# A change to a kernel

A Trainium2 kernel in raw Bass. Each change is traced through the code before it is run; then its result is given, and at the end why.

## The inputs

From the reference program:

~~~python
kernel_name = 'mk_xattn_ffn_d2_seqx_r4_265fa9'
~~~

The reference program's inputs, by name, type and shape:

~~~text
x: float32 [2, 1024, 256]
ctx_1024: float32 [2, 77, 256]
itok_BxS_0_511: int32 [2, 1024]
L0_xattn_Wq: float32 [256, 256]
L0_xattn_bq: float32 [256]
L0_xattn_Wk: float32 [256, 256]
L0_xattn_bk: float32 [256]
L0_xattn_Wv: float32 [256, 256]
L0_xattn_bv: float32 [256]
L0_xattn_Wo: float32 [256, 256]
L0_xattn_bo: float32 [256]
L0_ffn_gate_w: float32 [256, 8]
L0_ffn_gate_b: float32 [8]
L0_ffn_w1: float32 [8, 256, 256]
L0_ffn_b1: float32 [8, 256]
L0_ffn_w2: float32 [8, 256, 256]
L0_ffn_b2: float32 [8, 256]
L0_ffn_w3: float32 [8, 256, 256]
L0_ffn_b3: float32 [8, 256]
L1_xattn_w_kv_comp: float32 [256, 64]
L1_xattn_w_q_down: float32 [256, 96]
L1_xattn_w_q_up: float32 [96, 1024]
L1_xattn_w_q_rope: float32 [96, 1024]
L1_xattn_w_k_up: float32 [64, 1024]
L1_xattn_w_k_rope: float32 [64, 64]
L1_xattn_w_v_up: float32 [64, 1024]
L1_xattn_w_out: float32 [1024, 256]
L1_ffn_Wg: float32 [256, 8]
L1_ffn_We: float32 [8, 256, 256]
L1_ffn_be: float32 [8, 256]
~~~

## The kernel

This version passes the check below. Parts that the changes do not touch are left out, as marked.

~~~python
import numpy as np
import concourse.bass as bass
from concourse import mybir
from contextlib import ExitStack
P = 128
B = 2
S = 1024
D = 256
DK = D // P
TPB = S // P
NT = B * TPB
LK = 77
H = 16
HC = H // 2
UK = HC * LK
NJ = -(-UK // P)
HD = D // H
E = 8
# ... lines 19 to 21 left out
NL = 3
TOP = 2
NCH = (TOP * B * S + E * (P - 1)) // P
NSTR = 3
NIT = NCH // NSTR
STEPS = NL * NSTR
RING = 4
DQ = 96
DC = 64
RD = 64
NP2 = H // 2
SCALE = float(np.float32(1.0) / np.float32(np.sqrt(np.float32(2 * RD))))
# ... lines 34 to 36 left out
def rows(j):
    return min(P, UK - P * j)
def heads_of(j):
    h0 = P * j // LK
    return h0, (P * j + rows(j) - 1) // LK - h0 + 1
def v_unit(q):
    return q // (2 * NJ), q // NJ % 2, q % NJ
def bcast(ap, axis, n):
    u = ap.unsqueeze(axis)
    shape = list(u.shape)
    shape[axis] = n
    return u.broadcast_to(shape)
def build(nc, io):
# ... lines 50 to 55 left out
    with ExitStack() as st:
        def sb(name, shape, dt=F32):
            return st.enter_context(nc.sbuf_tensor(name, shape, dt))
        def sem(name):
            return st.enter_context(nc.semaphore(name))
        ps = st.enter_context(nc.psum_tensor("ps", [P, 8, 512], F32))
        x = sb("x", [P, B, TPB, D])
        ident = sb("ident", [P, P])
        stats = sb("stats", [P, 2, 6])
        st_all = sb("st_all", [P, B, TPB, 6])
        xs = sb("xs", [P, 2, D])
        mv = sb("mv", [P, B, TPB, 2])
        rstd = sb("rstd", [P, B, TPB])
        epsv = sb("epsv", [P, B, TPB])
# ... lines 70 to 86 stand in the diff
        def carve(cols):
            at[0] += cols
            return room[:, at[0] - cols:at[0]]
        wkup = carve(H * RD)[0:DC]
        wvup = carve(H * RD)[0:DC]
        wqupT = carve(NP2 * DQ).rearrange("p (q c) -> p q c", q=NP2)
        wout = carve(NP2 * D).rearrange("p (q d) -> p q d", q=NP2)
        wkvc = carve(DK * DC).rearrange("p (k c) -> p k c", k=DK)
        wkr = carve(2 * 2 * RD).rearrange("p (v r) -> p v r", v=2)[0:DC]
# ... lines 96 to 106 stand in the diff
        wq = sb("wq", [P, DK, D])
        wk = sb("wk", [P, DK, D])
        wv = sb("wv", [P, DK, D])
        wo = sb("wo", [P, DK, D])
        bq = sb("bq", [P, 2])
        bk = sb("bk", [P, 2])
# ... lines 113 to 115 left out
        vmask = sb("vmask", [P, NJ, HC])
# ... lines 117 to 120 left out
        vbd = sb("vbd", [P, B, 2, NJ, HC, VW1])
# ... lines 122 to 124 left out
        prT = sb("prT", [P, 2, NJ, P])
# ... lines 126 to 132 left out
        phase.close()
        phase = ExitStack()
# ... lines 135 to 154 left out
        chhot = sb("chhot", [P, TOP * NT, NCH])
        payload = sb("payload", [P, TOP * NT, 2, NCH])
        xng = payload[:].rearrange("p t v c -> p (t v c)")[:, 0:RING * D].rearrange("p (r d) -> p r d", r=RING)
        cmp8 = sb("cmp8", [P, NCH, E])
        ce = sb("ce", [P, NCH])
        ce_i = sb("ce_i", [P, NCH], I32)
        tok_i = sb("tok_i", [P, NCH], I32)
        wslot = sb("wslot", [P, NCH])
        wexp = sb("wexp", [P, NCH, E])
# ... lines 164 to 170 left out
        vbdT = work0[:].rearrange("p (q c) -> p q c", q=NP2)
        w_ = lambda q: work0[:, NSTR * D * q:NSTR * D * (q + 1)].rearrange("p (s d) -> p s d", s=NSTR)
        g0 = w_(0)
        hT = w_(1).rearrange("p s (k q) -> p s k q", k=DK)
        h0 = w_(2)
        y0 = w_(3)
# ... lines 177 to 193 stand in the diff
        be = sb("be", [E, D])
        lt = sb("lt", [P, 2, E])
        lmax = sb("lmax", [P, 2, E])
        lidx = sb("lidx", [P, 2, E], mybir.dt.uint32)
        lidf = sb("lidf", [P, 2, TOP])
        gt = sb("gt", [P, 2, TOP])
        gd = sb("gd", [P, 2, 2])
        goh = sb("goh", [P, 2, TOP, E])
        gates = sb("gates", [P, 2, E])
        gatesT = sb("gatesT", [E, 2, P])
        acc = sb("acc", [P, 2, D])
# ... lines 205 to 209 left out
        phase.close()
        by_k = lambda t: t.rearrange("p (k n) -> p k n", k=DK)
        S_ = lambda c: ps[:, 2 * c:2 * c + 2, 0:4 * LK].rearrange("p a (h k) -> p a h k", h=4)
        PTA = ps[:, 4, 0:3 * P].rearrange("p (j q) -> p j q", j=3)
        PTB = ps[:, 5, 0:2 * P].rearrange("p (j q) -> p j q", j=2)
# ... lines 215 to 219 left out
        x_in = [sem(f"x_in{g}") for g in range(2)]
        k_in = sem("k_in")
        v_in = sem("v_in")
        q_in = sem("q_in")
        g_in = sem("g_in")
        c_in = sem("c_in")
# ... lines 226 to 245 stand in the diff
        block = st.enter_context(nc.Block())
        def wait(eng, s, n):
            if not isinstance(n, int) or n > 0:
                eng.wait_ge(s, n)
        def tile_at(i, s):
            return s % 2, i + s // 2
        def pipeline(eng, body):
            body(-1, 1)
# ... lines 254 to 261 left out
        def live(i, s):
            return not isinstance(i, int) or 0 <= 2 * i + s < NT
        @block.sync
        def _(sp):
# ... lines 266 to 277 left out
            sp.dma_start(gw[:], io["L0_ffn_gate_w"].rearrange("(k p) e -> p k e", p=P)).then_inc(g_in, 16)
            sp.dma_start(gb[:], io["L0_ffn_gate_b"]).then_inc(g_in, 16)
            for l, n in enumerate(("L0_ffn_w1", "L0_ffn_w2", "L0_ffn_w3")):
                for k in range(DK):
                    sp.dma_start(w0[:, :, l, k, :], io[n][:, P * k:P * k + P, :].rearrange("e p o -> p e o")).then_inc(w0_in, 16)
            for dst, n in ((wkup, "L1_xattn_w_k_up"), (wvup, "L1_xattn_w_v_up"), (wqupT, "L1_xattn_w_q_up"), (trig[:], "c_trig"),
                           (seg_i[:], "itok_BxS_0_511"), (krt, "c_ktrig"), (iok[:], "c_iok")):
                sp.dma_start(dst, io[n]).then_inc(c_w, 16)
            sp.dma_start(wout, io["L1_xattn_w_out"].rearrange("(q p) n -> p q n", p=P)).then_inc(c_w, 16)
            sp.dma_start(wkvc, io["L1_xattn_w_kv_comp"].rearrange("(k p) n -> p k n", p=P)).then_inc(c_w, 16)
            sp.dma_start(wqd[:], io["L1_xattn_w_q_down"].rearrange("(k p) n -> p k n", p=P)).then_inc(c_w, 16)
            half = RD // 2
            wqr = io["L1_xattn_w_q_rope"].rearrange("c (h r) -> c h r", h=H)
            for dst, src in ((wr2[:, :, 0:RD], wqr), (wr2[:, :, RD:RD + half], wqr[:, :, half:RD]), (wr2[:, :, RD + half:], wqr[:, :, 0:half])):
                sp.dma_start(dst, src).then_inc(c_w, 16)
            for a in range(2):
                sp.dma_start(wkr[:, 0, RD * a:RD * a + RD], io["L1_xattn_w_k_rope"]).then_inc(c_w, 16)
                sp.dma_start(wkr[:, 1, RD * a:RD * a + half], io["L1_xattn_w_k_rope"][:, half:RD]).then_inc(c_w, 16)
                sp.dma_start(wkr[:, 1, RD * a + half:RD * a + RD], io["L1_xattn_w_k_rope"][:, 0:half]).then_inc(c_w, 16)
            sp.wait_ge(sA["x1_ready"], NT)
            for dst, n in ((tri, "c_tri"), (ones, "c_ones"), (iot, "c_iota"), (rev8, "c_rev8"), (tri8, "c_tri8"), (tokid, "c_tokid")):
                sp.dma_start(dst[:], io[n]).then_inc(sB["const"], 16)
            for n in range(NT):
                b, j = tile_at(0, n)
                sp.wait_ge(sB["xn_ready"], n + 1)
                sp.dma_start(io["xn_dram"][P * (TPB * b + j):P * (TPB * b + j + 1), :], xng[:, n % RING, :]).then_inc(stored[n % RING], 16)
            sp.wait_ge(sC["vw_ps"], 2 * NJ)
            sp.wait_ge(sC["kr_mul"], 3)
            for l, n in enumerate(("L0_ffn_b1", "L0_ffn_b2", "L0_ffn_b3")):
                sp.dma_start(b0[:, :, l, :], io[n].partition_broadcast(P)).then_inc(w0_in, 16)
            sp.wait_ge(sB["l_sb"], NL * NCH)
            for k in range(DK):
                sp.dma_start(by_k(we)[:, k, :].rearrange("p (e d) -> p e d", e=E), io["L1_ffn_We"][:, P * k:P * k + P, :].rearrange("e p d -> p e d")).then_inc(sD["we_in"], 16)
            sp.wait_ge(sB["x2_ready"], NT // 2)
            sp.dma_start(wg[:], io["L1_ffn_Wg"].rearrange("(k p) e -> p k e", p=P)).then_inc(sD["w_in"], 16)
            sp.dma_start(be[:], io["L1_ffn_be"]).then_inc(sD["w_in"], 16)
            sp.dma_start(iot8[:], io["c_iota"][:, 0:E]).then_inc(sD["w_in"], 16)
            for n in range(NT):
                b, j = tile_at(0, n)
                sp.wait_ge(sD["y_ready"], n + 1)
# ... lines 318 to 321 left out
        def _(pool):
# ... lines 323 to 325 left out
            pool.wait_ge(sA["aggr"], 1)
            nc.gpsimd.tensor_tensor(rstd[:], mv[:, :, :, 1], epsv[:], ALU.add).then_inc(sA["rstd"], 1)
            pool.wait_ge(sA["rstd"], 1)
            nc.gpsimd.tensor_tensor(rstd[:], rstd[:], power[:], ALU.pow).then_inc(sA["rstd"], 1)
            pool.wait_ge(v_in, 48)
            for g in range(5):
                pool.wait_ge(sA["kv_sb"], g + 2)
                for q in range(4):
                    b, c, j = v_unit(4 * g + q)
                    r = rows(j)
                    last = nc.gpsimd.tensor_tensor(vbd[0:r, b, c, j, :, 0:HD], VTMP[g][0:r, q].rearrange("p (h d) -> p h d", h=HC),
                                                   bcast(vmask[0:r, j], 2, HD), ALU.mult)
                last.then_inc(sA["vbd_ready"], 1)
            pool.wait_ge(q_in, 64)
            def body(i, u):
                if live(i, u):
                    b, j = tile_at(i, u)
                    jj = bass.ds(j, 1)
                    wait(pool, sA["xn_ready"], 2 * i + u + 1)
                    nc.gpsimd.tensor_tensor(x[:, b, jj, :].squeeze(1), x[:, b, jj, :].squeeze(1), bo[:], ALU.add).then_inc(sA["xo_ready"], 1)
            pipeline(pool, body)
            pool.wait_ge(sA["stats_kept"], NT)
            nc.gpsimd.memset(work0[:], 0.0).then_inc(sC["zero"], 1)
            pool.wait_ge(sA["aggr2"], NT)
            nc.gpsimd.tensor_tensor(rstd[:], mv[:, :, :, 1], epsv[:], ALU.add).then_inc(sB["rstd"], 1)
            pool.wait_ge(sB["rstd"], 1)
            nc.gpsimd.tensor_tensor(rstd[:], rstd[:], power[:], ALU.pow).then_inc(sB["rstd"], 1)
            pool.wait_ge(sC["kr_sb"], 1)
            for v in range(2):
                last = nc.gpsimd.tensor_tensor(kruv[:, v], kruv[:, v], bcast(krt[:, v], 1, B), ALU.mult)
                last.then_inc(sC["kr_mul"], 1)
            pool.wait_ge(sC["kr_mul"], 2)
            nc.gpsimd.tensor_tensor(kr2[:], kruv[:, 0], kruv[:, 1], ALU.add).then_inc(sC["kr_mul"], 1)
# ... lines 359 to 361 left out
            pool.wait_ge(sC["vw_ps"], 2 * NJ)
            for c in range(NCH):
                it, s = c // NSTR, c % NSTR
                if it:
                    pool.wait_ge(sB["tp_ps"], NL * NSTR * (it - 1) + s + 1)
                pool.indirect_dma_start(out=g0[:, s, :], out_offset=None, in_=io["xn_dram"],
                                        in_offset=bass.IndirectOffsetOnAxis(ap=tok_i[:, c:c + 1], axis=0)).then_inc(gathered[s], 16)
            def rstd_of(done, s):
                pool.wait_ge(done, NT)
# ... lines 371 to 376 stand in the diff
            nc.gpsimd.tensor_tensor(rstd[:], rstd[:], power[:], ALU.pow).then_inc(sC["rstd"], 1)
            def body(i, u):
                n = 2 * i + u
                def norm(m, c):
                    wait(pool, sC["rsum_done"], 2 * m + c + 1)
                    nc.gpsimd.tensor_tensor(pc[:, c], pc[:, c], bcast(psm[:, c], 2, LK), ALU.mult).then_inc(sC["norm_done"], 1)
                def sub(m, c):
                    wait(pool, sC["max_done"], 2 * m + c + 1)
                    nc.gpsimd.tensor_tensor(pc[:, c], pc[:, c], bcast(pmax[:, c], 2, LK), ALU.subtract).then_inc(sC["sub_done"], 1)
# ... lines 386 to 391 left out
                if live(i, u):
                    wait(pool, sD["we_hi"], n + 1)
                    cols = bass.ds(2 * WCOLS * i + WCOLS * u, WCOLS)
                    nc.gpsimd.tensor_tensor(we_lo[:, cols], we[:, cols], we_hi[:, cols], ALU.subtract).then_inc(sD["we_lo"], 1)
            pipeline(pool, body)
            rstd_of(sD["aggr"], sD["rstd"])
            def split_tile(i, s):
                m = 2 * i + s
                wait(pool, sD["hi"], m + 1)
                wait(pool, sD["e_ps"], 4 * m - 4)
                nc.gpsimd.tensor_tensor(xlo[:, s % 2], xnT[:, s % 2], xhi[:, s % 2], ALU.subtract).then_inc(sD["lo"], 1)
            def body(i, u):
# ... lines 404 to 406 left out
                if live(i, u):
                    wait(pool, sD["scaled"], n + 1)
                    wait(pool, sD["y_ready"], n - 1)
                    nc.gpsimd.tensor_tensor(part[:, u, 0], part[:, u, 0], part[:, u, 1], ALU.add).then_inc(sD["summed"], 1)
# ... lines 411 to 413 left out
        def _(act):
# ... lines 415 to 418 left out
            for b in range(B):
                for c in range(2):
                    last = nc.scalar.activation(vbd[:, b, c, :, :, HD], vmask[:], ACT.Copy)
            last.then_inc(sA["ones_ready"], 1)
            act.wait_ge(q_in, 64)
            def evac_xT(i, s):
                m = 2 * i + s
                wait(act, sA["xT_ps"], m + 1)
                wait(act, sA["q_ps"], m - 1)
                nc.scalar.activation(xnT[:, s % 2], XT, ACT.Copy).then_inc(sA["xT_sb"], 1)
            def evac_q(i, s):
                m = 2 * i + s
                wait(act, sA["q_ps"], m + 1)
                wait(act, sA["s_ps"], 2 * m - 2)
                for c in range(2):
                    last = nc.scalar.activation(qT[:, s % 2, c, :], QT[:, c], ACT.Identity, bias=bq[:, c:c + 1])
                last.then_inc(sA["q_ready"], 1)
            evac_xT(0, 0)
            evac_q(0, 0)
            def body(i, u):
                n = 2 * i + u
                if isinstance(i, int) and n == 0:
                    act.wait_ge(sA["vbd_ready"], 5)
                def weights(c):
                    wait(act, sA["pta_ps"], 2 * n + c + 1)
                    wait(act, sA["o_ps"], n)
                    nc.scalar.activation(prT[:, c, 0:3, :], PTA, ACT.Copy).then_inc(sA["pta_ev"], 1)
                    wait(act, sA["ptb_ps"], 2 * n + c + 1)
                    nc.scalar.activation(prT[:, c, 3, :], PTB[:, 0], ACT.Copy)
                    nc.scalar.activation(prT[0:rows(4), c, 4, :], PTB[0:rows(4), 1], ACT.Copy).then_inc(sA["ptb_ev"], 1)
                def exponentials(c):
                    wait(act, sA["sub_done"], 2 * n + 3 + c)
                    nc.scalar.activation(pr[:, c], pr[:, c], ACT.Exp).then_inc(sA["exp_done"], 1)
                if live(i, u):
                    weights(0)
                if live(i, u - 1):
                    wait(act, sA["oT_ps"], n)
                    wait(act, sA["out_ps"], n - 1)
                    nc.scalar.activation(oT[:], OT, ACT.Copy).then_inc(sA["oT_sb"], 1)
# ... lines 458 to 468 left out
            def copies(ps_sem, k, dst, src, sb_sem, scale=1.0):
                act.wait_ge(ps_sem, k)
                nc.scalar.activation(dst, src, ACT.Copy, scale=scale).then_inc(sb_sem, 1)
# ... lines 472 to 474 left out
            copies(sC["kr_ps"], 1, kruv.rearrange("p v b k -> p (v b k)"), ps[:, 3, 0:2 * B * LK], sC["kr_sb"], scale=SCALE)
            def body(i):
                for r in range(RING):
                    n = RING * i + r
                    act.wait_ge(sB["xT_ps"], n + 1)
                    wait(act, sB["lg_ps"], n - 1)
                    nc.scalar.activation(xnT[:, r % 2], ps[:, r, 0:D].rearrange("p (k q) -> p k q", k=DK), ACT.Copy).then_inc(sB["xT_sb"], 1)
# ... lines 482 to 484 left out
            for g in range(6):
                if g == 3:
                    act.wait_ge(sB["chain"], 3)
# ... lines 488 to 491 left out
                copies(sC["a_ps"], g + 1, anope[:].rearrange("p b (q a) k -> p a q b k", a=2)[:, a, q0:q0 + nh],
                       ps[0:DQ, g % 2, 0:nh * B * LK].rearrange("p (h b k) -> p h b k", h=nh, b=B), sC["a_sb"], scale=SCALE)
            act.wait_ge(sC["zero"], 1)
            for b in range(B):
                if b:
                    act.wait_ge(sC["vw_ps"], NJ)
                act.wait_ge(sC["v_ps"], 3)
                for q in range(NP2):
                    for a in range(2):
                        r = slice(RD * a, RD * a + RD)
                        last = nc.scalar.activation(vbdT[r, q, P + LK * a:P + LK * a + LK], ps[r, VBANK[q // 3], (q % 3) * B * LK + b * LK:(q % 3) * B * LK + (b + 1) * LK], ACT.Copy)
                last.then_inc(sC["v_sb"], 1)
                for m in range(NJ):
                    act.wait_ge(sC["vw_ps"], NJ * b + m + 1)
                    for a in range(2):
                        c, j = (2 * m + a) // NJ, (2 * m + a) % NJ
                        last = nc.scalar.activation(vw[0:rows(j), b, c, j, :], ps[0:rows(j), m % 2, D * a:D * a + D], ACT.Copy)
                    last.then_inc(sC["vw_sb"], 1)
            act.wait_ge(sB["ind_ps"], 1)
            for g in range(4):
                last = nc.scalar.activation(indT[:, 4 * g:4 * g + 4, :], ps[0:E, g, :].rearrange("e (t q) -> e t q", q=P), ACT.Copy)
            last.then_inc(sB["ind_sb"], 1)
            def evac(it, k):
                l, s = k // NSTR, k % NSTR
                act.wait_ge(sB["tp_ps"], STEPS * it + k + 1)
                nc.scalar.activation(hT[:, s], ps[:, s, 0:D].rearrange("p (k q) -> p k q", k=DK),
                                     ACT.Relu if l else ACT.Copy).then_inc(sB["tp_sb"], 1)
            def outputs(it, s):
                act.wait_ge(sB["l_sb"], STEPS * it + STEPS - NSTR + s + 1)
                wait(act, sB["v_ps"], NSTR * (it - 1) + s + 1)
                nc.scalar.activation(y0[:, s], h0[:, s], ACT.Relu).then_inc(sB["y_ready"], 1)
# ... lines 523 to 527 left out
                outputs(it, 0)
            chunks(0, first=True)
            chunks(1)
            with act.Fori(2, NIT) as it:
                chunks(it)
            for s in range(1, NSTR):
# ... lines 534 to 539 stand in the diff
                nc.scalar.activation(xnT[:, s % 2], ps[:, 6, 0:D].rearrange("p (k q) -> p k q", k=DK), ACT.Copy).then_inc(sC["xT_sb"], 1)
            def evac_qc(i, s):
# ... lines 542 to 548 stand in the diff
                n = 2 * i + u
# ... lines 550 to 559 stand in the diff
                if live(i, u):
                    weights(0)
                    weights(1)
                if live(i, u + 1):
                    exponentials(0)
                if live(i, u + 2):
# ... lines 566 to 569 left out
                if isinstance(i, int) and n == 0:
                    act.wait_ge(sD["we_in"], 32)
                if live(i, u):
                    cols = bass.ds(2 * WCOLS * i + WCOLS * u, WCOLS)
                    nc.scalar.activation(we_hi[:, cols], we[:, cols], ACT.Copy).then_inc(sD["we_hi"], 1)
            pipeline(act, body)
            def evac_xT(i, s):
                m = 2 * i + s
                wait(act, sD["xT_ps"], m + 1)
                wait(act, sD["lg_ps"], m - 1)
                wait(act, sD["lo"], m - 1)
                nc.scalar.activation(xnT[:, s % 2], ps[:, 4, 0:D].rearrange("p (k q) -> p k q", k=DK), ACT.Copy).then_inc(sD["xT_sb"], 1)
                wait(act, sD["xT_sb"], m + 1)
                wait(act, sD["e_ps"], 4 * m - 4)
                nc.scalar.activation(xhi[:, s % 2], xnT[:, s % 2], ACT.Copy).then_inc(sD["hi"], 1)
            evac_xT(0, 0)
            def body(i, u):
                n = 2 * i + u
                if live(i, u + 1):
                    wait(act, sD["diff"], n + 2)
                    nc.scalar.activation(gd[:, 1 - u, 1:2], gd[:, 1 - u, 0:1], ACT.Exp).then_inc(sD["exp"], 1)
                if live(i, u + 2):
                    evac_xT(i, u + 2)
                if live(i, u):
                    wait(act, sD["e_ps"], 4 * n + 4)
                    wait(act, sD["y_ready"], n - 1)
                    for a in range(EA):
                        e = E - EA + a
                        last = nc.scalar.activation(part[:, u, a], ps[:, e // 2, D * (e % 2):D * (e % 2) + D], ACT.Copy, scale=gates[:, u, e:e + 1])
                    last.then_inc(sD["scaled"], 1)
                if live(i, u + 1):
                    wait(act, sD["gT_ps"], n + 2)
                    wait(act, sD["be_ps"], n)
                    nc.scalar.activation(gatesT[:, 1 - u, :], ps[0:E, 6, 0:P], ACT.Copy).then_inc(sD["gT_sb"], 1)
            pipeline(act, body)
        @block.vector
        def _(dve):
            dve.wait_ge(sA["ctxT_ps"], 1)
            nc.vector.tensor_copy(ctxT[:], ps[:, 6, 0:DK * B * LK].rearrange("p (k b q) -> p k b q", k=DK, b=B)).then_inc(sA["ctxT_sb"], 1)
            dve.wait_ge(sA["ctxT_sb"], 1)
            for k in range(DK):
                last = nc.vector.tensor_copy(ctx_rep[:, k], bcast(ctxT[:, k], 2, HC))
            last.then_inc(sA["rep_ready"], 1)
            def normalise(i, s):
                b, j = tile_at(i, s)
                n = 2 * i + s
                wait(dve, sA["xT_ps"], n - 1)
                jj = bass.ds(j, 1)
                nc.vector.tensor_scalar(xn[:, b], x[:, b, jj, :], mv[:, b, jj, 0:1], rstd[:, b, jj],
                                        ALU.subtract, ALU.mult).then_inc(sA["xn_ready"], 1)
            def keep_stats(i, s):
                b, j = tile_at(i, s)
                nc.vector.tensor_copy(st_all[:, b, bass.ds(j, 1), :].squeeze(1), stats[:, b]).then_inc(sA["stats_kept"], 1)
            def input_stats(g):
# ... lines 624 to 627 left out
                last.then_inc(sA["stats"], 1)
            def add_value_bias(g):
                dve.wait_ge(sA["kv_ps"], g + 2)
# ... lines 631 to 633 left out
                last.then_inc(sA["kv_sb"], 1)
# ... lines 635 to 660 left out
            def body(i, u):
# ... lines 662 to 664 left out
                    nc.vector.tensor_reduce(nmax[:, c], S_(c), AX.X, ALU.max).then_inc(sA["max_done"], 1)
                def subtract(c):
# ... lines 667 to 677 left out
                    nc.vector.tensor_tensor(on[:], O_[:, :, :, 0:HD], bcast(rsum[:], 3, HD), ALU.mult).then_inc(sA["on_ready"], 1)
# ... lines 679 to 692 left out
                    nc.vector.tensor_tensor(xs[:, b], x[:, b, jj, :].squeeze(1), OUT, ALU.add).then_inc(sA["x1_ready"], 1)
# ... lines 694 to 699 left out
                    nc.vector.tensor_copy(x[:, b, jj, :].squeeze(1), xs[:, b]).then_inc(sA["x1_kept"], 1)
# ... lines 701 to 783 left out
            then(nc.vector.tensor_tensor(chhot[:], bcast(rc[:, 1], 2, NCH), bcast(iot[:, 0:NCH], 1, TOP * NT), ALU.is_equal))
# ... lines 785 to 788 left out
            for k in range(TOP):
                nc.vector.tensor_tensor(pay[:, k, :, 0, :], hot[:, k], bcast(tokid[:], 2, NCH), ALU.mult)
                nc.vector.tensor_tensor(pay[:, k, :, 1, :], hot[:, k], bcast(top[:, k], 2, NCH), ALU.mult).then_inc(sB["payload"], 1)
            for g in range(4):
                a = slice(8 * g, 8 * g + 8)
# ... lines 794 to 796 left out
            then(nc.vector.tensor_tensor(cmp8[:], bcast(iot[:, 0:NCH], 2, E), bcast(cend[:], 1, NCH), ALU.is_ge))
# ... lines 798 to 800 left out
            then(nc.vector.tensor_tensor(cmp8[:], bcast(ce[:], 2, E), bcast(iot[:, 0:E], 1, NCH), ALU.is_equal))
            dve.wait_ge(sB["rowhot_used"], 4)
            nc.vector.tensor_copy(tok_i[:], ps[:, 6, 0:NCH]).then_inc(sB["tok_ready"], 1)
            then(nc.vector.tensor_copy(wslot[:], ps[:, 6, NCH:2 * NCH]))
# ... lines 805 to 808 left out
            def add_bias(it, k, e):
                l, s = k // NSTR, k % NSTR
                dve.wait_ge(sB["l_ps"], STEPS * it + k + 1)
                if l == 0:
                    wait(dve, sB["y_ready"], NSTR * (it - 1) + s + 1)
                nc.vector.tensor_tensor(h0[:, s], ps[:, s, D:2 * D], b0[:, bass.ds(e, 1), l, :].squeeze(1), ALU.add).then_inc(sB["l_sb"], 1)
# ... lines 815 to 823 left out
            dve.wait_ge(sB["v_ps"], NCH)
            nc.vector.tensor_copy(vT[:], ps[:, 3:5, 0:E]).then_inc(sB["vT_sb"], 1)
            for m in range(NT // 2):
                b, j = 2 * m // TPB, 2 * m % TPB
                dve.wait_ge(sB["o_ps"], m + 1)
                nc.vector.tensor_tensor(x[:, b, j:j + 2, :], x[:, b, j:j + 2, :], ps[:, m % 4, :].rearrange("p (t d) -> p t d", t=2), ALU.add).then_inc(sB["x2_ready"], 1)
                dve.wait_ge(sB["x2_ready"], m + 1)
                for q in range(2):
                    last = nc.vector.bn_stats(stats[:, q], x[:, b, j + q, :])
                last.then_inc(sB["stats"], 1)
                dve.wait_ge(sB["stats"], m + 1)
                for q in range(2):
                    last = nc.vector.bn_aggr(mv[:, b, j + q], stats[:, q])
                last.then_inc(sB["aggr"], 1)
            def normalise3(i, s):
                n = 2 * i + s
                b, j = tile_at(i, s)
                jj = bass.ds(j, 1)
# ... lines 842 to 849 stand in the diff
                    b, j = tile_at(i, u + 1)
                    wait(dve, sC["rope_ps"], 4 * (n + 1) + g + 1)
                    wait(dve, sC["s_ps"], 2 * n + 1 + g // 2)
                    nc.vector.tensor_tensor(rot[:, g], ps[:, 6, :].rearrange("p (h q) -> p h q", h=4),
                                            bcast(trig[:, bass.ds(P * j, P)], 1, 4), ALU.mult).then_inc(sC["rot_ready"], 1)
                def mask(c):
                    b, j = tile_at(i, u + 1)
                    m = 2 * (n + 1) + c + 1
                    wait(dve, sC["s_ps"], m)
                    wait(dve, sC["ptb_ps"], m - 2)
                    nc.vector.tensor_tensor(pc[:, c].rearrange("p (a h) k -> p a h k", a=2), S_(c),
                                            negm[:, bass.ds(TPB * b + j, 1), :].unsqueeze(1).broadcast_to([P, 2, 4, LK]),
                                            ALU.add).then_inc(sC["mask_done"], 1)
                    wait(dve, sC["mask_done"], m)
                    nc.vector.tensor_reduce(pmax[:, c], pc[:, c], AX.X, ALU.max).then_inc(sC["max_done"], 1)
                def total(m, c):
                    k = 2 * m + c + 1
                    wait(dve, sC["exp_done"], k)
                    wait(dve, sC["norm_done"], k - 2)
# ... lines 869 to 885 stand in the diff
                    wait(dve, sC["x_ready"], n)
# ... lines 887 to 894 stand in the diff
                    wait(dve, sC["out_ps"], n + 1)
                    wait(dve, sC["x_kept"], n - 1)
                    wait(dve, sC["stats"], n)
                    nc.vector.tensor_tensor(xs[:, b], x[:, b, jj, :].squeeze(1), ps[:, 7, 0:D], ALU.add).then_inc(sC["x_ready"], 1)
                if live(i, u - 1):
                    if not live(i, u):
                        wait(dve, sC["stats"], n)
                    nc.vector.tensor_copy(st_all[:, bb, jb, :].squeeze(1), stats[:, bb]).then_inc(sC["stats_kept"], 1)
            pipeline(dve, body)
            dve.wait_ge(sC["stats_kept"], NT)
            for b in range(B):
                for j in range(TPB):
                    nc.vector.bn_aggr(mv[:, b, j], st_all[:, b, j]).then_inc(sD["aggr"], 1)
            def normalise4(i, s):
# ... lines 909 to 911 left out
                wait(dve, sD["xT_ps"], n - 1)
                nc.vector.tensor_scalar(xn[:, b], x[:, b, jj, :], mv[:, b, jj, 0:1], rstd[:, b, jj],
                                        ALU.subtract, ALU.mult).then_inc(sD["xn_ready"], 1)
            dve.wait_ge(sD["rstd"], 2)
            dve.wait_ge(sD["w_in"], 48)
            normalise4(0, 0)
            def body(i, u):
# ... lines 919 to 921 left out
                def link(ins):
                    step[0] += 1
                    ins.then_inc(sD["chain"], 1)
                def linked():
                    wait(dve, sD["chain"], LINKS * (n + 1) + step[0])
                def weigh(e):
                    if live(i, u):
                        if e % 2 == 0:
                            wait(dve, sD["e_ps"], 4 * n + e // 2 + 1)
                        wait(dve, sD["acc"], ACCS * n + e + 1)
                        nc.vector.scalar_tensor_tensor(acc[:, u], ps[:, e // 2, D * (e % 2):D * (e % 2) + D], gates[:, u, e:e + 1], acc[:, u],
                                                       ALU.mult, ALU.add).then_inc(sD["acc"], 1)
                ahead = live(i, u + 1)
                if ahead:
                    wait(dve, sD["lg_ps"], n + 2)
# ... lines 937 to 943 left out
                if ahead:
                    link(nc.vector.max(lmax[:, v], lt[:, v]))
                    linked()
                    nc.vector.tensor_tensor(gd[:, v, 0:1], lmax[:, v, 1:2], lmax[:, v, 0:1], ALU.subtract).then_inc(sD["diff"], 1)
                    link(nc.vector.max_index(lidx[:, v], lmax[:, v], lt[:, v]))
                if live(i, u):
                    b, j = tile_at(i, u)
                    jj = bass.ds(j, 1)
                    wait(dve, sD["be_ps"], n + 1)
                    nc.vector.tensor_tensor(acc[:, u], x[:, b, jj, :].squeeze(1), ps[:, 7, 0:D], ALU.add).then_inc(sD["acc"], 1)
# ... lines 954 to 957 left out
                if ahead:
                    wait(dve, sD["exp"], n + 2)
                    nc.vector.tensor_scalar(gt[:, v, 0:1], gd[:, v, 1:2], 1.0, None, ALU.add).then_inc(sD["chain2"], 1)
                    linked()
                    link(nc.vector.tensor_tensor(goh[:, v], bcast(iot8[:], 1, TOP), bcast(lidf[:, v], 2, E), ALU.is_equal))
                    wait(dve, sD["chain2"], 2 * (n + 1) + 1)
                    nc.vector.reciprocal(gt[:, v, 0:1], gt[:, v, 0:1]).then_inc(sD["chain2"], 1)
                weigh(1)
                if live(i, u - 1):
                    wait(dve, sD["summed"], n)
                    wait(dve, sD["acc"], ACCS * n)
                    wait(dve, written[v], (16 * i - 16) if u == 0 else 16 * i)
                    nc.vector.tensor_tensor(y[:, v], acc[:, v], part[:, v, 0], ALU.add).then_inc(sD["y_ready"], 1)
# ... lines 971 to 991 left out
        def _(pe):
# ... lines 993 to 1044 left out
                    nc.tensor.transpose(PTB[0:rows(4), 1], flat[:, 4 * P:UK], ident[:]).then_inc(sA["ptb_ps"], 1)
# ... lines 1046 to 1185 left out
            pe.wait_ge(sC["vw_sb"], 2 * NJ)
# ... lines 1187 to 1192 left out
            def values(it, s):
                pe.wait_ge(sB["y_ready"], NSTR * it + s + 1)
# ... lines 1195 to 1199 left out
                last.then_inc(sB["v_ps"], 1)
            def expert_of(it, s):
                return nc.tensor.value_load(ce_i[0:1, bass.ds(NSTR * it + s, 1)], min_val=0, max_val=E - 1)
            def transpose_step(it, k):
                s = k % NSTR
                if k < NSTR:
                    pe.wait_ge(gathered[s], 16 * (it + 1))
                    wait(pe, sB["l_sb"], STEPS * (it - 1) + STEPS - NSTR + s + 1)
                else:
                    pe.wait_ge(sB["l_sb"], STEPS * it + k - NSTR + 1)
# ... lines 1210 to 1213 left out
            def layer_step(it, k, e):
                l, s = k // NSTR, k % NSTR
                pe.wait_ge(sB["tp_sb"], STEPS * it + k + 1)
                for m in range(DK):
                    last = nc.tensor.matmul(ps[:, s, D:2 * D], hT[:, s, m, :], w0[:, bass.ds(e, 1), l, m, :].squeeze(1),
# ... lines 1219 to 1242 left out
            pe.wait_ge(sB["v_sb"], 1)
            for m in range(NT // 2):
# ... lines 1245 to 1248 left out
                last.then_inc(sB["o_ps"], 1)
            pe.wait_ge(sB["x2_ready"], NT // 2)
            def transpose_tile(i, s):
                m = 2 * i + s
                wait(pe, sC["xn_ready"], m + 1)
                wait(pe, sC["rot_ready"], 4 * m)
                for k in range(DK):
                    last = nc.tensor.transpose(ps[:, 6, P * k:P * k + P], xn[:, s % 2, P * k:P * k + P], ident[:])
                last.then_inc(sC["xT_ps"], 1)
            def latents(i, s):
                wait(pe, sC["xT_sb"], 2 * i + s + 1)
                for k in range(DK):
                    last = nc.tensor.matmul(ps[0:DQ, 6, D:D + P], wqd[:, k, :], xnT[:, s % 2, k, :], start=k == 0, stop=k == DK - 1)
# ... lines 1262 to 1295 stand in the diff
                        last = nc.tensor.matmul(ps[:, g, LK * h:LK * h + LK], rot[:, g, h, :], kr2[:, v, :],
                                                start=False, stop=h == 3, skip_group_check=True)
# ... lines 1298 to 1304 stand in the diff
                    transpose_weights(0)
                if live(i, u + 1):
                    project(1)
                    nope(1)
                    rope(0)
                    project(2)
# ... lines 1311 to 1314 left out
                if live(i, u + 1):
                    project(3)
                    nope(3)
                    rope(2)
                if live(i, u + 2):
                    transpose_tile(i, u + 2)
# ... lines 1321 to 1326 stand in the diff
                    latents(i, u + 2)
                if live(i, u):
                    last = apply_weights(1)
# ... lines 1330 to 1336 stand in the diff
            def transpose_tile(i, s):
                m = 2 * i + s
                wait(pe, sD["xn_ready"], m + 1)
                wait(pe, sD["xT_sb"], m)
                for k in range(DK):
                    last = nc.tensor.transpose(ps[:, 4, P * k:P * k + P], xn[:, s % 2, P * k:P * k + P], ident[:])
                last.then_inc(sD["xT_ps"], 1)
            transpose_tile(0, 0)
            def body(i, u):
                n = 2 * i + u
                v = 1 - u
                def experts(g):
                    if g < 3:
                        wait(pe, sD["acc"], ACCS * (n - 1) + 2 * g + 3)
                    else:
                        wait(pe, sD["scaled"], n)
                    if g == 0:
                        wait(pe, sD["lo"], n + 1)
                    terms = [(a, w, k) for a, w in ((xhi, we_hi), (xhi, we_lo), (xlo, we_hi)) for k in range(DK)]
                    for t, (a, w, k) in enumerate(terms):
                        last = nc.tensor.matmul(ps[:, g, :], a[:, u, k, :], by_k(w)[:, k, 2 * D * g:2 * D * g + 2 * D],
                                                start=t == 0, stop=t == len(terms) - 1)
                    last.then_inc(sD["e_ps"], 1)
                if live(i, u + 1):
                    wait(pe, sD["xT_sb"], n + 2)
                    wait(pe, sD["chain"], LINKS * n + 1)
                    for k in range(DK):
                        last = nc.tensor.matmul(ps[:, 5, 0:E], xnT[:, v, k, :], wg[:, k, :], start=k == 0, stop=k == DK - 1)
                    last.then_inc(sD["lg_ps"], 1)
                if live(i, u):
                    experts(0)
                    wait(pe, sD["gT_sb"], n + 1)
                    wait(pe, sD["acc"], ACCS * (n - 1) + 1)
                    nc.tensor.matmul(ps[:, 7, 0:D], gatesT[:, u, :], be[:], start=True, stop=True).then_inc(sD["be_ps"], 1)
# ... lines 1371 to 1376 left out
                if live(i, u + 1):
                    wait(pe, sD["chain"], LINKS * (n + 2))
                    wait(pe, sD["gT_sb"], n + 1)
                    nc.tensor.transpose(ps[0:E, 6, 0:P], gates[:, v, :], ident[:]).then_inc(sD["gT_ps"], 1)
# ... lines 1381 to 1415 left out
    data = {n: np.ascontiguousarray(inputs[n]) for n in _INS}
    for n in ('L0_xattn_bq', 'L0_xattn_bk'):
        data[n] = np.ascontiguousarray(data[n].reshape(2, P).T)
# ... lines 1419 to 1430 left out
~~~

## The check

Each version is built for the chip and then run in the instruction-level simulator with its race detector on. The run must end, and the outputs must be finite and agree with the reference within bounds. A version can fail by a data race, a semaphore race, a deadlock, NaN or inf, wrong values, a read of memory that it has not written, or a refusal by the build. The simulator fills memory that was never written with NaN and refuses most reads of bytes that still belong to an earlier tile. The race detector takes semaphore waits and drains, with what follows from them, as order. Queue order serves between TensorE's matmuls and transposes, except in the row-tile case below; on another engine it does not order a compute instruction's write after an earlier compute instruction's read, whatever the distance. It also counts as data races, when nothing orders them, two engines on one PSUM bank and 32-partition quadrant, reads included; two matmuls from different row tiles of one tiling mode into one bank and quadrant; and two Pool instructions in which different Q7 cores both read or both write the same 16 partitions, the cores being counted from each operand's start partition. A wait on an engine's compute instruction covers its earlier compute instructions. Most reads of SBUF or PSUM bytes last written under another tensor's name are refused, padding included.

## Change 1, to the kernel above

~~~diff
--- before.py
+++ after.py
@@ -70,17 +70,24 @@
         power = sb("power", [P, B, TPB])
         xn = sb("xn", [P, 2, D])
         xnT = sb("xnT", [P, 2, DK, P])
-        b0 = sb("b0", [P, E, NL, D])
         wqd = sb("wqd", [P, DK, DQ])
-        wr2 = sb("wr2", [DQ, H, 2 * RD])
         trig = sb("trig", [P, S])
         negm = sb("negm", [P, NT, LK])
         seg_i = sb("seg_i", [P, NT], I32)
         seg = sb("seg", [P, 2, NT])
         iok = sb("iok", [P, LK])
+        kr2 = sb("kr2", [P, B, LK])
+        gw = sb("gw", [P, DK, E])
+        gb = sb("gb", [E, 1])
+        ctxT = sb("ctxT", [P, DK, B, LK])
+        early = ExitStack()
+        def sb(name, shape, dt=F32):
+            return early.enter_context(nc.sbuf_tensor(name, shape, dt))
+        b0 = sb("b0", [P, E, NL, D])
+        wr2 = sb("wr2", [DQ, H, 2 * RD])
         anope = sb("anope", [DQ, B, H, LK])
-        kr2 = sb("kr2", [P, B, LK])
         vw = sb("vw", [P, B, 2, NJ, D])
+        w0 = sb("w0", [P, E, NL, DK, D])
         knT = vw[:].rearrange("p b c j d -> p (b c j d)")[:, 0:NP2 * B * LK].rearrange("p (q b k) -> p q b k", q=NP2, b=B)
         room = b0[:].rearrange("p e l d -> p (e l d)")
         at = [0]
@@ -96,11 +103,6 @@
         kvcT = carve(B * LK)[0:DC]
         krt = carve(2 * LK).rearrange("p (v k) -> p v k", v=2)
         kruv = carve(2 * B * LK).rearrange("p (v b k) -> p v b k", v=2, b=B)
-        gw = sb("gw", [P, DK, E])
-        gb = sb("gb", [E, 1])
-        ctxT = sb("ctxT", [P, DK, B, LK])
-        experts0 = ExitStack()
-        w0 = experts0.enter_context(nc.sbuf_tensor("w0", [P, E, NL, DK, D], F32))
         phase = ExitStack()
         def sb(name, shape, dt=F32):
             return phase.enter_context(nc.sbuf_tensor(name, shape, dt))
@@ -177,17 +179,26 @@
         vT = sb("vT", [P, DK, E])
         v0 = sb("v0", [E, D])
         phase.close()
-        experts0.close()
+        early.close()
         phase = ExitStack()
+        wr_hi = sb("wr_hi", [DQ, H, 2 * RD], F32R)
+        an_hi = sb("an_hi", [DQ, B, H, LK], F32R)
+        pcT_lo = sb("pcT_lo", [P, 2, NJ, P], F32R)
+        qc_hi = sb("qc_hi", [DQ, 2, P], F32R)
+        sb("rest_of_b0", [P, E * NL * D - H * 2 * RD - B * H * LK - 2 * NJ * P - 2 * P])
+        wr_lo = sb("wr_lo", [DQ, H, 2 * RD], F32R)
+        an_lo = sb("an_lo", [DQ, B, H, LK], F32R)
+        vw_lo = sb("vw_lo", [P, B, 2, NJ, D], F32R)
         NW = DK * E * D
         WCOLS = NW // NT
         we = sb("we", [P, NW])
         we_hi = sb("we_hi", [P, NW], F32R)
         we_lo = sb("we_lo", [P, NW], F32R)
-        qc = sb("qc", [DQ, 2, P])
+        vw_hi = sb("vw_hi", [P, B, 2, NJ, D], F32R)
+        qc_lo = sb("qc_lo", [DQ, 2, P], F32R)
         rot = sb("rot", [P, 4, 4, P])
         pc = sb("pc", [P, 2, HC, LK])
-        pcT = sb("pcT", [P, 2, NJ, P])
+        pcT_hi = sb("pcT_hi", [P, 2, NJ, P], F32R)
         pmax = sb("pmax", [P, 2, HC])
         psm = sb("psm", [P, 2, HC])
         wg = sb("wg", [P, DK, E])
@@ -226,20 +237,21 @@
         w0_in = sem("w0_in")
         const_set = sem("const_set")
         sA = {n: sem("a_" + n) for n in (
-            "stats aggr rstd ones_ready kv_ps kv_sb kbd_ready vbd_ready ctxT_ps ctxT_sb rep_ready "
-            "xn_ready xT_ps xT_sb q_ps q_ready s_ps max_done sub_done exp_done pta_ps ptb_ps pta_ev ptb_ev "
-            "o_ps rsum_done on_ready oT_ps oT_sb out_ps x1_ready aggr2 stats2 xo_ready x1_kept stats_kept").split()}
+            "stats aggr rstd ones_ready kv_ps kv_sb kbd_ready vbd_ready ctxT_ps ctxT_sb rep_ready xn_ready xT_ps xT_sb q_ps "
+            "q_ready s_ps max_done sub_done exp_done pta_ps ptb_ps pta_ev ptb_ev o_ps rsum_done on_ready oT_ps oT_sb out_ps "
+            "x1_ready aggr2 stats2 xo_ready x1_kept stats_kept").split()}
         sB = {n: sem("b_" + n) for n in (
             "const rstd xn_ready xT_ps xT_sb lg_ps lg_sb chain gexp pT_ps ind_ps ind_sb rank_ps payload rowhot rowhot_used "
             "tok_ready route_ready tp_ps tp_sb l_ps l_sb y_ready v_ps vT_sb v_tp v_sb o_ps x2_ready stats aggr").split()}
         stored = [sem(f"b_stored{r}") for r in range(RING)]
         gathered = [sem(f"b_gathered{s}") for s in range(NSTR)]
         sC = {n: sem("c_" + n) for n in (
-            "mask set kvc_ps kvc_sb kn_ps kn_sb v_ps v_sb a_ps a_sb kr_ps kr_sb kr_mul vw_ps vw_sb zero work_free "
-            "aggr rstd xn_ready xT_ps xT_sb qc_ps qc_sb rope_ps rot_ready s_ps mask_done max_done sub_done exp_done sum_done rsum_done norm_done "
-            "pta_ps ptb_ps pta_ev ptb_ev out_ps x_ready x_kept stats stats_kept").split()}
+            "const_hi const_lo vw_lo1 lo_done qlo kvc_ps kvc_sb kn_ps kn_sb v_ps v_sb a_ps a_sb kr_ps kr_sb kr_mul vw_ps "
+            "vw_sb zero rstd xn_ready xT_ps xT_sb qc_ps qc_sb rope_ps rot_ready s_ps mask_done max_done sub_done exp_done "
+            "sum_done rsum_done norm_done pta_ps ptb_ps pta_ev ptb_ev out_ps x_ready x_kept stats stats_kept").split()}
         sD = {n: sem("d_" + n) for n in (
-            "we_in we_hi we_lo hi lo scaled summed acc w_in aggr rstd xn_ready xT_ps xT_sb lg_ps chain diff exp gates gT_ps gT_sb be_ps e_ps chain2 y_ready").split()}
+            "we_in we_hi we_lo hi lo scaled summed acc w_in aggr rstd xn_ready xT_ps xT_sb lg_ps chain diff exp gT_ps gT_sb "
+            "be_ps e_ps chain2 y_ready").split()}
         written = [sem(f"d_written{u}") for u in range(2)]
         c_w = sem("c_w")
         VBANK = (2, 3, 7)
@@ -371,6 +383,9 @@
                 nc.gpsimd.tensor_tensor(rstd[:], mv[:, :, :, 1], epsv[:], ALU.add).then_inc(s, 1)
                 pool.wait_ge(s, 1)
                 nc.gpsimd.tensor_tensor(rstd[:], rstd[:], power[:], ALU.pow).then_inc(s, 1)
+            for k, (lo, whole, hi) in enumerate(((wr_lo[:], wr2[:], wr_hi[:]), (an_lo[:], anope[:], an_hi[:]), (vw_lo[:, 0], vw[:, 0], vw_hi[:, 0]))):
+                pool.wait_ge(sC["const_hi"], k + 1)
+                nc.gpsimd.tensor_tensor(lo, whole, hi, ALU.subtract).then_inc(sC["const_lo"], 1)
             pool.wait_ge(sB["aggr"], NT // 2)
             nc.gpsimd.tensor_tensor(rstd[:], mv[:, :, :, 1], epsv[:], ALU.add).then_inc(sC["rstd"], 1)
             pool.wait_ge(sC["rstd"], 1)
@@ -534,6 +549,12 @@
                 outputs(NIT - 1, s)
             act.wait_ge(sB["v_tp"], 1)
             nc.scalar.activation(v0[:], ps[0:E, 5, 0:D], ACT.Copy).then_inc(sB["v_sb"], 1)
+            act.wait_ge(sB["l_sb"], NL * NCH)
+            act.wait_ge(c_w, 19 * 16)
+            act.wait_ge(sC["a_sb"], 6)
+            act.wait_ge(sC["vw_sb"], 2 * NJ)
+            for hi, whole in ((wr_hi[:], wr2[:]), (an_hi[:], anope[:]), (vw_hi[:, 0], vw[:, 0]), (vw_hi[:, 1], vw[:, 1])):
+                nc.scalar.activation(hi, whole, ACT.Copy).then_inc(sC["const_hi"], 1)
             def evac_xT(i, s):
                 m = 2 * i + s
                 wait(act, sC["xT_ps"], m + 1)
@@ -542,7 +563,7 @@
                 m = 2 * i + s
                 wait(act, sC["qc_ps"], m + 1)
                 wait(act, sC["s_ps"], 2 * m - 2)
-                nc.scalar.activation(qc[:, s % 2, :], ps[0:DQ, 6, D:D + P], ACT.Copy).then_inc(sC["qc_sb"], 1)
+                nc.scalar.activation(qc_hi[:, s % 2, :], ps[0:DQ, 6, D:D + P], ACT.Copy).then_inc(sC["qc_sb"], 1)
             evac_xT(0, 0)
             evac_qc(0, 0)
             def body(i, u):
@@ -550,10 +571,10 @@
                 def weights(c):
                     wait(act, sC["pta_ps"], 2 * n + c + 1)
                     wait(act, sC["out_ps"], n)
-                    nc.scalar.activation(pcT[:, c, 0:3, :], PTA, ACT.Copy).then_inc(sC["pta_ev"], 1)
+                    nc.scalar.activation(pcT_hi[:, c, 0:3, :], PTA, ACT.Copy).then_inc(sC["pta_ev"], 1)
                     wait(act, sC["ptb_ps"], 2 * n + c + 1)
-                    nc.scalar.activation(pcT[:, c, 3, :], PTB[:, 0], ACT.Copy)
-                    nc.scalar.activation(pcT[0:rows(4), c, 4, :], PTB[0:rows(4), 1], ACT.Copy).then_inc(sC["ptb_ev"], 1)
+                    nc.scalar.activation(pcT_hi[:, c, 3, :], PTB[:, 0], ACT.Copy)
+                    nc.scalar.activation(pcT_hi[0:rows(4), c, 4, :], PTB[0:rows(4), 1], ACT.Copy).then_inc(sC["ptb_ev"], 1)
                 def exponentials(c):
                     wait(act, sC["sub_done"], 2 * n + 3 + c)
                     nc.scalar.activation(pc[:, c], pc[:, c], ACT.Exp).then_inc(sC["exp_done"], 1)
@@ -842,8 +863,15 @@
                 wait(dve, sC["xT_ps"], n - 1)
                 nc.vector.tensor_scalar(xn[:, b], x[:, b, jj, :], mv[:, b, jj, 0:1], rstd[:, b, jj],
                                         ALU.subtract, ALU.mult).then_inc(sC["xn_ready"], 1)
+            def latents_lo(i, s):
+                m = 2 * i + s
+                wait(dve, sC["qc_sb"], m + 1)
+                nc.vector.tensor_tensor(qc_lo[:, s % 2, :], ps[0:DQ, 6, D:D + P], qc_hi[:, s % 2, :], ALU.subtract).then_inc(sC["qlo"], 1)
+            dve.wait_ge(sC["const_hi"], 4)
+            nc.vector.tensor_tensor(vw_lo[:, 1], vw[:, 1], vw_hi[:, 1], ALU.subtract).then_inc(sC["vw_lo1"], 1)
             dve.wait_ge(sC["rstd"], 2)
             normalise3(0, 0)
+            latents_lo(0, 0)
             def body(i, u):
                 n = 2 * i + u
                 def rotate(g):
@@ -869,17 +897,35 @@
                     nc.vector.tensor_reduce(psm[:, c], pc[:, c], AX.X, ALU.add).then_inc(sC["sum_done"], 1)
                     wait(dve, sC["sum_done"], k)
                     nc.vector.reciprocal(psm[:, c], psm[:, c]).then_inc(sC["rsum_done"], 1)
+                def weights_lo(c):
+                    m = 2 * n + c + 1
+                    wait(dve, sC["pta_ev"], m)
+                    nc.vector.tensor_tensor(pcT_lo[:, c, 0:3, :], PTA, pcT_hi[:, c, 0:3, :], ALU.subtract)
+                    wait(dve, sC["ptb_ev"], m)
+                    nc.vector.tensor_tensor(pcT_lo[:, c, 3, :], PTB[:, 0], pcT_hi[:, c, 3, :], ALU.subtract)
+                    r = rows(4)
+                    nc.vector.tensor_tensor(pcT_lo[0:r, c, 4, :], PTB[0:r, 1], pcT_hi[0:r, c, 4, :], ALU.subtract).then_inc(sC["lo_done"], 1)
                 if live(i, u + 1):
                     rotate(0)
+                if live(i, u):
+                    total(n, 1)
                 if live(i, u + 2):
                     normalise3(i, u + 2)
                 if live(i, u + 1):
                     rotate(1)
+                if live(i, u):
+                    weights_lo(0)
+                if live(i, u + 1):
                     rotate(2)
                     mask(0)
                     rotate(3)
+                if live(i, u):
+                    weights_lo(1)
+                if live(i, u + 1):
                     total(n + 1, 0)
                     mask(1)
+                if live(i, u + 2):
+                    latents_lo(i, u + 2)
                 if live(i, u - 1):
                     bb, j = tile_at(i, u - 1)
                     jb = bass.ds(j, 1)
@@ -887,8 +933,6 @@
                     wait(dve, sC["stats_kept"], n - 2)
                     nc.vector.bn_stats(stats[:, bb], xs[:, bb]).then_inc(sC["stats"], 1)
                     nc.vector.tensor_copy(x[:, bb, jb, :].squeeze(1), xs[:, bb]).then_inc(sC["x_kept"], 1)
-                if live(i, u + 1):
-                    total(n + 1, 1)
                 if live(i, u):
                     b, j = tile_at(i, u)
                     jj = bass.ds(j, 1)
@@ -1262,34 +1306,38 @@
                 last.then_inc(sC["qc_ps"], 1)
             transpose_tile(0, 0)
             latents(0, 0)
+            pe.wait_ge(sC["const_lo"], 2)
             def body(i, u):
                 n = 2 * i + u
                 v = 1 - u
                 def transpose_weights(c):
                     flat = pc[:, c].rearrange("p h k -> p (h k)")
                     wait(pe, sC["norm_done"], 2 * n + c + 1)
-                    wait(pe, sC["pta_ev"], 2 * n + c)
+                    wait(pe, sC["lo_done"], 2 * n + c)
                     for j in range(3):
                         last = nc.tensor.transpose(PTA[:, j], flat[:, P * j:P * j + P], ident[:])
                     last.then_inc(sC["pta_ps"], 1)
-                    wait(pe, sC["ptb_ev"], 2 * n + c)
                     nc.tensor.transpose(PTB[:, 0], flat[:, 3 * P:4 * P], ident[:])
                     nc.tensor.transpose(PTB[0:rows(4), 1], flat[:, 4 * P:UK], ident[:]).then_inc(sC["ptb_ps"], 1)
                 def apply_weights(c):
-                    wait(pe, sC["ptb_ev"], 2 * n + c + 1)
+                    wait(pe, sC["lo_done"], 2 * n + c + 1)
                     for j in range(NJ):
-                        last = nc.tensor.matmul(ps[:, 7, 0:D], pcT[0:rows(j), c, j, :], vw[0:rows(j), u, c, j, :],
-                                                start=c == 0 and j == 0, stop=c == 1 and j == NJ - 1)
+                        r = slice(0, rows(j))
+                        for t, (a, w) in enumerate(((pcT_hi, vw_hi), (pcT_hi, vw_lo), (pcT_lo, vw_hi))):
+                            last = nc.tensor.matmul(ps[:, 7, 0:D], a[r, c, j, :], w[r, u, c, j, :],
+                                                    start=c == 0 and j == 0 and t == 0, stop=c == 1 and j == NJ - 1 and t == 2)
                     return last
                 def project(g):
                     wait(pe, sC["rot_ready"], 4 * (n + 1) + g)
                     for h in range(4 * g, 4 * g + 4):
-                        last = nc.tensor.matmul(ps[:, 6, P * (h % 4):P * (h % 4) + P], wr2[:, h, :], qc[:, v, :], start=True, stop=True)
+                        for t, (w, q) in enumerate(((wr_hi, qc_hi), (wr_hi, qc_lo), (wr_lo, qc_hi))):
+                            last = nc.tensor.matmul(ps[:, 6, P * (h % 4):P * (h % 4) + P], w[:, h, :], q[:, v, :], start=t == 0, stop=t == 2)
                     last.then_inc(sC["rope_ps"], 1)
                 def nope(g):
                     wait(pe, sC["mask_done"], 2 * n + 1 + g // 2)
-                    nc.tensor.matmul(ps[:, g, 0:4 * LK], qc[:, v, :], anope[:, v, 4 * g:4 * g + 4, :].rearrange("p h k -> p (h k)"),
-                                     start=True, stop=False, skip_group_check=True)
+                    for t, (q, w) in enumerate(((qc_hi, an_hi), (qc_hi, an_lo), (qc_lo, an_hi))):
+                        nc.tensor.matmul(ps[:, g, 0:4 * LK], q[:, v, :], w[:, v, 4 * g:4 * g + 4, :].rearrange("p h k -> p (h k)"),
+                                         start=t == 0, stop=False, skip_group_check=True)
                 def rope(g):
                     wait(pe, sC["rot_ready"], 4 * (n + 1) + g + 1)
                     for h in range(4):
@@ -1298,7 +1346,7 @@
                     if g % 2:
                         last.then_inc(sC["s_ps"], 1)
                 if live(i, u + 1):
-                    wait(pe, sC["qc_sb"], n + 2)
+                    wait(pe, sC["qlo"], n + 2)
                     project(0)
                     nope(0)
                 if live(i, u):
@@ -1321,6 +1369,9 @@
                 if live(i, u + 1):
                     rope(3)
                 if live(i, u):
+                    if isinstance(i, int) and n == 0:
+                        pe.wait_ge(sC["const_lo"], 3)
+                        pe.wait_ge(sC["vw_lo1"], 1)
                     wait(pe, sC["x_ready"], n)
                     apply_weights(0)
                 if live(i, u + 2):
@@ -1330,7 +1381,7 @@
                     last.then_inc(sC["out_ps"], 1)
             pipeline(pe, body)
             pe.wait_ge(sC["x_ready"], NT)
-            pe.wait_ge(sC["ptb_ev"], 2 * NT)
+            pe.wait_ge(sC["lo_done"], 2 * NT)
             pe.wait_ge(sC["mask_done"], 2 * NT)
             pe.wait_ge(sD["w_in"], 48)
             pe.wait_ge(sD["we_lo"], NT)
~~~

### Trace

1. Hunks in order.
   - Allocation: `b0`, `wr2`, `anope`, `vw`, `w0` move to a stack `early`. `gw`, `gb`, `ctxT`, `kr2` move before it.
   - Third phase: `early.close()`, then F32R hi/lo tensors over the old bytes, with `vw_hi`, `qc_lo`, `pcT_hi` after `we_lo`.
   - Semaphores: `const_hi`, `const_lo`, `vw_lo1`, `lo_done`, `qlo` added; unused-looking names dropped.
   - Pool: three subtractions. ACT: four waits, four whole-tensor copies, renamed evacuations.
   - DVE: `latents_lo`, `weights_lo`, the `vw_lo[:, 1]` subtraction, `total(n, 1)` moved one body later.
   - PE: three-term products, waits on `lo_done`, `qlo`, `const_lo`, `vw_lo1`.

2. Overlay in bytes per partition.
   - `b0` 24576, `wr2` 8192, `anope` 9856, `vw` 20480, `w0` 49152.
   - New: `wr_hi` 8192 + `an_hi` 9856 + `pcT_lo` 5120 + `qc_hi` 1024 = 24192. `rest_of_b0` is 6144-2048-2464-1280-256 = 96 floats, 384 bytes, giving 24576.
   - So `wr_lo`, `an_lo`, `vw_lo` lie exactly on `wr2`, `anope`, `vw`, and the three `we` tensors (3 x 16384) fill `w0`.
   - `vw_hi` starts where the second phase started. The growth is about 20 KiB and the full total cannot be formed, since allocations are left out; the visible sizes come to roughly 198 KiB with estimates, under the 208 KiB that remain.

3. Does writing over `b0` race? `room` carvings are finished before b0 is loaded, because sp waits `vw_ps` and `kr_mul` first. The bias reader is DVE `add_bias`, and ACT now has `act.wait_ge(sB["l_sb"], NL * NCH)`, which covers all of them. The lo subtractions read and write the same addresses element by element within one instruction, with the hi copy ordered by `const_hi`. No race here.

4. Is 19*16 right for `c_w`? Seven in the first loop, then `wout`, `wkvc`, `wqd`, three for `wr2`, and two times three for `wkr`: 19. `wr2` is complete in all its DQ rows. `anope` is filled by six `a_sb` copies over `0:DQ`, and the copy takes DQ rows. Both sources are whole.

5. Is `vw` whole when it is copied? The new lines are `(vw_hi[:, 0], vw[:, 0]), (vw_hi[:, 1], vw[:, 1])`, over all 128 partitions, c = 0..1, j = 0..4.
   - Its writer is `vw[0:rows(j), b, c, j, :]`. UK = 8*77 = 616, so rows(4) = 616-512 = 104. For j = 4, partitions 104 to 127 get nothing.
   - The alias `knT` covers floats 0 to NP2*B*LK = 1232 of a partition's 5120. For b=0, c=0, j=4 (floats 1024 to 1279) it covers part. For b=0, c=1, j=4 it covers none, as that block is floats 2304 to 2559; nor does it reach b=1.
   - `vw` comes before the phases on the stack, so no earlier tensor held its bytes.
   - No printed line, old or added, writes `vw[104:128, :, 1, 4, :]`. The old consumer sliced `vw[0:rows(j), ...]` and needed no fill. The new matmuls slice by `r`, but the copies and the subtractions (`vw[:, 0]`, `vw[:, 1]`) do not.
   - The third ACT copy therefore reads bytes that nothing has written. A fill in a left-out line cannot be excluded, but none is shown.

6. Is `vw_hi` safe against second-phase readers? ACT writes it after `v_tp`, which follows `v_ps` at NCH, so gathers, `y0` and the value products are done. The remaining readers are the `o_ps` matmuls of PE, which use the indicator and `v0`. ACT does not wait for `x2_ready` or `o_ps`. The address of `indT` is in left-out lines. `vT` and `v0` come last in the phase, beyond `chhot` 4992, `payload` 9984, `cmp8` 1248 and `work0`, well over 20480. An overlap with `indT` stays possible and unproved.

7. Bank 6 with `latents_lo`. ACT reads it in `evac_qc`, then DVE reads after `qc_sb` m+1. PE's next write there is `project(0)` behind `wait(pe, sC["qlo"], n + 2)`: for n=-1 that is 1, met by the prologue `latents_lo(0, 0)`. For n=7 it is 9, met in body 6. `qc_hi` for m is rewritten only after `s_ps` 2m-2, so tile m-2 has been read.

8. Banks 4 and 5. DVE subtracts after `pta_ev` and `ptb_ev`; PE's next transposes wait `lo_done` 2n+c, and that count sits on the last DVE subtraction, which covers the two before it. `pcT_hi` is rewritten after `out_ps` n, itself behind PE's `lo_done` waits. Each subtraction has one PSUM operand, which VectorE allows: the Trainium skill's "PSUM — Partial Sum Buffer" page permits at most one PSUM tensor input.

9. Deadlock over the moved `total`. In body 0, DVE does `rotate(0)`, which needs PE's `project(0)` for tile 1, ahead of everything else that PE does there. Then `total(0, 1)` needs exp_done 2, from ACT body -1 after `mask(1)` in DVE body -1. Then `weights_lo(0)` needs pta_ev 1, after PE `transpose_weights(0)`. `weights_lo(1)` follows `rotate(3)`, so PE's `rope(3)` can proceed. `latents_lo(2)` comes before PE's body 1 asks for `qlo` 3. In the last body, n=15, `total(15, 1)` still runs and `lo_done` reaches 32 = 2*NT. Pool's order is partly left out, but the visible waits form no cycle.

10. Arithmetic. The hi*hi + hi*lo + lo*hi pattern is that of `we_hi`/`we_lo`; start is set only on the first term, and `nope` leaves the group open for `rope`. Values look right where defined, and the undefined rows of `vw_hi` never enter a matmul.

11. Weighing. The unsliced copy of `vw` is met on every schedule, before any third-phase attention tile, and on the printed lines reads rows 104 to 127 of j = 4 unwritten. The possible `indT` overlap is second and unproved. The forecast is a read of never-written memory at the `vw_hi` copy; if an unseen fill exists, the rest would likely hold.

Verdict before the run: it reads memory that it has not written, or goes out of bounds (chance of passing: 27 in 100).

### Result

The version read memory that it had not written, or went out of bounds.

~~~text
RuntimeError: Attempt to read data for sbuf tensor vw (id: 30) accessed memory that's partially uninitialized
~~~

## Trying a fix

Step 5 found this: tensor vw in the message is read by the whole-tensor copies to vw_hi, including rows 104 to 127 of j = 4. The Pool and DVE subtractions repeat the slip; all three need the writer's rows(4) limit, which the matmuls already keep.

~~~diff
--- before.py
+++ after.py
@@ -384,7 +384,10 @@
                 pool.wait_ge(s, 1)
                 nc.gpsimd.tensor_tensor(rstd[:], rstd[:], power[:], ALU.pow).then_inc(s, 1)
-            for k, (lo, whole, hi) in enumerate(((wr_lo[:], wr2[:], wr_hi[:]), (an_lo[:], anope[:], an_hi[:]), (vw_lo[:, 0], vw[:, 0], vw_hi[:, 0]))):
+            for k, (lo, whole, hi) in enumerate(((wr_lo[:], wr2[:], wr_hi[:]), (an_lo[:], anope[:], an_hi[:]))):
                 pool.wait_ge(sC["const_hi"], k + 1)
                 nc.gpsimd.tensor_tensor(lo, whole, hi, ALU.subtract).then_inc(sC["const_lo"], 1)
+            pool.wait_ge(sC["const_hi"], 3)
+            nc.gpsimd.tensor_tensor(vw_lo[:, 0, :, 0:4, :], vw[:, 0, :, 0:4, :], vw_hi[:, 0, :, 0:4, :], ALU.subtract)
+            nc.gpsimd.tensor_tensor(vw_lo[0:rows(4), 0, :, 4, :], vw[0:rows(4), 0, :, 4, :], vw_hi[0:rows(4), 0, :, 4, :], ALU.subtract).then_inc(sC["const_lo"], 1)
             pool.wait_ge(sB["aggr"], NT // 2)
             nc.gpsimd.tensor_tensor(rstd[:], mv[:, :, :, 1], epsv[:], ALU.add).then_inc(sC["rstd"], 1)
@@ -554,6 +557,9 @@
             act.wait_ge(sC["a_sb"], 6)
             act.wait_ge(sC["vw_sb"], 2 * NJ)
-            for hi, whole in ((wr_hi[:], wr2[:]), (an_hi[:], anope[:]), (vw_hi[:, 0], vw[:, 0]), (vw_hi[:, 1], vw[:, 1])):
+            for hi, whole in ((wr_hi[:], wr2[:]), (an_hi[:], anope[:])):
                 nc.scalar.activation(hi, whole, ACT.Copy).then_inc(sC["const_hi"], 1)
+            for b in range(B):
+                nc.scalar.activation(vw_hi[:, b, :, 0:4, :], vw[:, b, :, 0:4, :], ACT.Copy)
+                nc.scalar.activation(vw_hi[0:rows(4), b, :, 4, :], vw[0:rows(4), b, :, 4, :], ACT.Copy).then_inc(sC["const_hi"], 1)
             def evac_xT(i, s):
                 m = 2 * i + s
@@ -869,5 +875,6 @@
                 nc.vector.tensor_tensor(qc_lo[:, s % 2, :], ps[0:DQ, 6, D:D + P], qc_hi[:, s % 2, :], ALU.subtract).then_inc(sC["qlo"], 1)
             dve.wait_ge(sC["const_hi"], 4)
-            nc.vector.tensor_tensor(vw_lo[:, 1], vw[:, 1], vw_hi[:, 1], ALU.subtract).then_inc(sC["vw_lo1"], 1)
+            nc.vector.tensor_tensor(vw_lo[:, 1, :, 0:4, :], vw[:, 1, :, 0:4, :], vw_hi[:, 1, :, 0:4, :], ALU.subtract)
+            nc.vector.tensor_tensor(vw_lo[0:rows(4), 1, :, 4, :], vw[0:rows(4), 1, :, 4, :], vw_hi[0:rows(4), 1, :, 4, :], ALU.subtract).then_inc(sC["vw_lo1"], 1)
             dve.wait_ge(sC["rstd"], 2)
             normalise3(0, 0)
~~~

Every read of vw in the third phase now stays within rows that the vw copies write, and the matmuls read no others of vw_hi and vw_lo. Each pair signals on its second instruction, so const_hi still ends at 4, const_lo at 3 and vw_lo1 at 1; no space is added. The main risk is hidden: the vw_hi copies may overwrite indT while the o_ps matmuls still read it, as they carry no wait on o_ps. Chance of passing: 60 in 100.

The patched version passed the check.

The run confirms that, with the sliced accesses, the check meets no unwritten byte of `vw`, and it reported no race at `indT`, whose address stands in left-out lines; the patched version was not run on a chip. The patch cures the fault and gives up nothing of the change, at four more instructions. The hunks were tested only together. A fill of all of `vw`, ordered by a wait before its first write, should also satisfy the rule; it was not run.

## Why change 1 failed

The deciding rule is the check's: memory that was never written may not be read by a copy or a subtraction such as these, whether or not the value is used later. Before the change every printed read of `vw` in the third phase was the sliced matmul operand, `vw[0:rows(j), u, c, j, :]`, so the missing rows needed no fill.

By the code, the new matmuls slice with `r = slice(0, rows(j))`, so the stray rows would reach no product on a chip; only the checker objects (chip not run).

The trace in hindsight. The forecast before the first run was right, and step 5 decided it. The count of 19 transfers, the overlay sums (24192 + 384 = 24576) and the `knT` extent of 1232 floats recount correctly. Step 8 gives `pcT_hi` "rewritten after `out_ps` n", as the code does.

One slip, without effect: step 9 calls n=15 the last body, but VectorE increments `stats_kept` for tile n - 1 under `if live(i, u - 1)` and then waits for NT, so a body with n=16 follows; its count of 32 stands. Step 2's space total, step 6's `indT` address and step 9's Pool order rested on left-out lines; step 5 also allowed for an unseen fill. The first result settles that no fill covers all the bytes read. Step 6's doubt returned in the forecast of the try: the patched version keeps those waits and that layout, and passed the check, so the simulator found no race there; nothing is settled for a chip.

To carry over. When a change adds a wider read of a buffer whose writer slices to `rows(j)`, compute the last block's rows and check that the new read stays within what was written, or that a fill ordered before it wrote the rest.
